# A change to a kernel

A Trainium2 kernel in raw Bass. Each change is traced through the code before it is run; then its result is given, and at the end why.

## The inputs

The reference program's inputs, by name, type and shape:

~~~text
L0_attn_x: float32 [32, 256, 128]
L0_attn_w_qkv: float32 [384, 128]
L0_attn_b_qkv: float32 [384]
L0_attn_w1_write: float32 [64, 128]
L0_attn_w2_write: float32 [64, 128]
L0_attn_w1_read: float32 [64, 128]
L0_attn_w2_read: float32 [64, 128]
L0_attn_w_out: float32 [128, 128]
L0_attn_b_out: float32 [128]
L0_attn_decay_logits: float32 [16]
L0_attn_bias_scale: float32 [16]
L0_ffn_Wg: float32 [128, 8]
L0_ffn_W1: float32 [8, 128, 256]
L0_ffn_W2: float32 [8, 128, 256]
L0_ffn_W3: float32 [8, 256, 128]
L0_c: float32 [32, 128]
L0_wmod: float32 [128, 768]
~~~

## The kernel

This version passes the check below. Parts that the changes do not touch are left out, as marked.

~~~python
import concourse.bass as bass
from concourse import mybir
from contextlib import ExitStack
fp32 = mybir.dt.float32
f32r = mybir.dt.float32r
bf16 = mybir.dt.bfloat16
i32 = mybir.dt.int32
u32 = mybir.dt.uint32
ALU = mybir.AluOpType
ACT = mybir.ActivationFunctionType
AX = mybir.AxisListType
P = 128
NB, T, D = 32, 256, 128
H, DH, PD = 16, 8, 4
NT = T // P
E, HF = 8, 256
NF = 4
NV = DH + 6 + 6
GR = 64
SCALE = float(DH) ** -0.5
EPS = 1e-5
MASK = -1e30
class Signal:
    def __init__(self, sem, per):
        self.sem, self.per = sem, per
def wait(eng, signal, batch, k=None):
    value = batch * signal.per + (signal.per if k is None else k)
    if not isinstance(value, int) or value > 0:
        eng.wait_ge(signal.sem, value)
def settle(eng, settled):
    eng.sem_inc(settled, 1)
JOBS = [
    (0, "k3", 0, 0), (0, "q3", 0, 1),
    (1, "norm", 2, 0), (1, "head1", -1, 1), (1, "line0", 2, 0),
    (2, "k0", 1, 1), (2, "q0", 1, 0), (2, "line1", 2, 1),
    (3, "max1", 0, 0), (3, "attnT", -1, 1), (3, "norm2", -2, 0),
    (4, "k1", 1, 1), (4, "q1", 1, 0), (4, "route", -2, 1),
    (5, "head0", 0, 0), (5, "out", -1, 1), (5, "qkv0", 2, 0),
    (6, "k2", 1, 1), (6, "q2", 1, 0), (6, "res", -1, 1),
    (7, "max0", 1, 0), (7, "qkv1", 2, 1),
]
SPLITS = (1, 2, 4, 5)
BANK = {name: bank for _, name, _, bank in JOBS}
def span(start, count):
    return slice(start, start + count) if isinstance(start, int) else bass.ds(start, count)
def one(batch):
    return span(batch, 1)
def live(batch):
    return not isinstance(batch, int) or 0 <= batch < NB
def before(n, b):
    bank, m = JOBS[n][3], n
    while True:
        m -= 1
        if m < 0:
            m, b = len(JOBS) - 1, b - 1
        if JOBS[m][3] == bank and live(b + JOBS[m][2]):
            return JOBS[m][1], b + JOBS[m][2]
        if isinstance(b, int) and b < -3:
            return None
def iterations(engine, body):
    for b in (-2, -1, 0, 1):
        body(b, b % 2)
    with engine.Fori(1, NB // 2 - 1) as i:
        body(i * 2, 0)
        body(i * 2 + 1, 1)
    for b in (NB - 2, NB - 1, NB, NB + 1):
        body(b, b % 2)
def pair_heads(p):
    g = p % 2
    return g, [(4 * (p // 2) + g + 2 * n, 2 * (p // 2) + n) for n in range(2)]
def build(nc, x, w_qkv, b_qkv, w1_write, w2_write, w1_read, w2_read, w_out, b_out,
          decay_logits, bias_scale, Wg, W1, W2, W3, c, wmod, out):
    with ExitStack() as whole:
        def sb(stack, name, shape, dt=fp32):
            return stack.enter_context(nc.sbuf_tensor(name, shape, dt))
        def sem(name):
            return whole.enter_context(nc.semaphore(name))
        def signal(name, per=1):
            return Signal(sem(name), per)
        x_all = sb(whole, "x_all", [P, NB * NT * D])
        h2_all = sb(whole, "h2_all", [P, NB * T])
        route_w = sb(whole, "route_w", [P, NB * NT * E])
        mod = sb(whole, "mod", [P, 6, NB])
        ident = sb(whole, "ident", [P, P])
        ones = sb(whole, "ones", [P, P])
        attention = whole.enter_context(ExitStack())
        a = lambda name, shape, dt=fp32: sb(attention, name, shape, dt)
        w_proj = a("w_proj", [P, 640])
        w_outT = a("w_outT", [P, P])
        bias_qkv = a("bias_qkv", [P, 3 * D])
        gate_bias = a("gate_bias", [P, NB])
        wg_sb = a("wg_sb", [P, E])
        identb = a("identb", [P, P], bf16)
        identr = a("identr", [P, P], f32r)
        causal = a("causal", [P, P], bf16)
        decay = a("decay", [P, H, P])
        decay_q = a("decay_q", [P, H])
        decay_k = a("decay_k", [P, H])
        bscale = a("bscale", [P, H])
        pick = a("pick", [P, 8, P], f32r)
        keep_f = a("keep_f", [P, 1])
        keep_i = a("keep_i", [P, 1])
        iota8 = a("iota8", [P, E])
        neg_half = a("neg_half", [P, 2 * NT * H])
        setup(nc, ExitStack(), sem, sb, locals())
        attend(nc, whole, attention, sb, sem, signal, locals())
        attention.close()
        experts(nc, whole, sb, sem, signal, locals())
def setup(nc, stack, sem, sb, v):
    x, mod, ident, ones = v["x"], v["mod"], v["ident"], v["ones"]
    w_proj, decay = v["w_proj"], v["decay"]
    with stack:
        s = lambda name, shape, dt=fp32: sb(stack, name, shape, dt)
        wq_raw = s("wq_raw", [P, 3, D])
        wl_raw = s("wl_raw", [PD * H, 4, D])
        wo_raw = s("wo_raw", [P, D])
        c_raw = s("c_raw", [NB, D])
        wmod_sb = s("wmod_sb", [P, 6 * D])
        bout = s("bout", [P, 1])
        logit = s("logit", [P, H])
        az = s("az", [P, H]); ez = s("ez", [P, H]); lz = s("lz", [P, H]); lam = s("lam", [P, H]); lam2 = s("lam2", [P, H])
        silu_c = s("silu_c", [P, NB])
        dist_i = s("dist_i", [P, P], i32); dist = s("dist", [P, P])
        col_i = s("col_i", [P, 1], i32); col = s("col", [P, 1]); rcol = s("rcol", [P, 1])
        e_i = s("e_i", [P, E], i32)
        mask0 = s("mask0", [P, P]); mask1 = s("mask1", [P, P])
        pick0 = s("pick0", [P, 8, P]); pick1 = s("pick1", [P, 8, P])
        kf = [s(f"kf{n}", [P, 1]) for n in range(7)]
        ga_abs = s("ga_abs", [P, 2, NB]); ga_sign = s("ga_sign", [P, 2, NB]); ga_two = s("ga_two", [P, 2, NB])
        tA = stack.enter_context(nc.psum_tensor("tA", [P, 512], fp32))
        tB = stack.enter_context(nc.psum_tensor("tB", [P, 512], fp32))
        tC = stack.enter_context(nc.psum_tensor("tC", [P, 512], fp32))
        ld_w, ld_c, ld_v, ld_x, ld_d = (sem(n) for n in ("ld_w", "ld_c", "ld_v", "ld_x", "ld_d"))
        pool_step, ident_ok, dist_ok, cols_ok = (sem(n) for n in ("pool_step", "ident_ok", "dist_ok", "cols_ok"))
        wT_ok, cT_ok, silu_ok, mod_ok, modded = (sem(n) for n in ("wT_ok", "cT_ok", "silu_ok", "mod_ok", "modded"))
        az_ok, ln_ok, lam_ok, arg_ok, exp_ok = (sem(n) for n in ("az_ok", "ln_ok", "lam_ok", "arg_ok", "exp_ok"))
        dve_step, act_step, setup_done = sem("dve_step"), sem("act_step"), sem("setup_done")
        xd = x.rearrange("b (t p) d -> p (b t) d", p=P)
        with nc.Block() as block:
            @block.sync
            def _(sp):
                sp.dma_start(wq_raw[:], v["w_qkv"].rearrange("(m p) d -> p m d", p=P)).then_inc(ld_w, 16)
                for n, w in enumerate(("w2_write", "w1_read", "w2_read", "w1_write")):
                    sp.dma_start(wl_raw[:, n, :], v[w]).then_inc(ld_w, 16)
                sp.dma_start(wo_raw[:], v["w_out"]).then_inc(ld_w, 16)
                for n in range(8):
                    k = NB * NT // 8
                    sp.dma_start(v["x_all"][:, n * k * D:(n + 1) * k * D].rearrange("p (n d) -> p n d", d=D), xd[:, n * k:(n + 1) * k, :]).then_inc(ld_x, 16)
                sp.wait_ge(ld_x, 128)
            @block.gpsimd
            def _(pool):
                n = [0]
                def step(ins):
                    ins.then_inc(pool_step, 1)
                    n[0] += 1
                    pool.wait_ge(pool_step, n[0])
                step(nc.gpsimd.memset(ident[:], 0.0))
                nc.gpsimd.affine_select(out=ident[:], in_=ident[:], compare_op=ALU.not_equal, fill=1.0, base=0,
                                        pattern=[[-1, P]], channel_multiplier=1).then_inc(ident_ok, 1)
                step(nc.gpsimd.iota(dist_i[:], pattern=[[1, P]], base=0, channel_multiplier=-1))
                nc.gpsimd.tensor_scalar(dist[:], dist_i[:], 0.0, None, ALU.max).then_inc(dist_ok, 1)
                step(nc.gpsimd.iota(col_i[:], pattern=[[0, 1]], base=0, channel_multiplier=1))
                step(nc.gpsimd.tensor_copy(col[:], col_i[:]))
                nc.gpsimd.tensor_scalar(rcol[:], col[:], -1.0, float(P), ALU.mult, ALU.add).then_inc(cols_ok, 1)
                step(nc.gpsimd.iota(e_i[:], pattern=[[1, E]], base=0, channel_multiplier=0))
                nc.gpsimd.tensor_copy(v["iota8"][:], e_i[:])
# ... lines 167 to 194 left out
            def _(pe):
                pe.wait_ge(ident_ok, 1)
                pe.wait_ge(ld_c, 16 * 2)
                nc.tensor.transpose(tC[:, 256:256 + NB], c_raw[:], ident[0:NB, 0:NB]).then_inc(cT_ok, 1)
                pe.wait_ge(ld_w, 16 * 6)
                for m in range(3):
# ... lines 201 to 206 left out
                for m in range(6):
                    last = nc.tensor.matmul(tC[:, m * NB:(m + 1) * NB], wmod_sb[:, m * D:(m + 1) * D], silu_c[:],
                                            start=True, stop=True)
                last.then_inc(mod_ok, 1)
            @block.scalar
            def _(act):
# ... lines 213 to 219 left out
                act.wait_ge(cT_ok, 1)
                nc.scalar.activation(silu_c[:], tC[:, 256:256 + NB], ACT.Silu).then_inc(silu_ok, 1)
                act.wait_ge(az_ok, 1)
                nc.scalar.activation(ez[:], az[:], ACT.Exp, scale=-1.0).then_inc(act_step, 1)
# ... lines 224 to 231 left out
            def _(dve):
                n = [0]
                def step(ins):
                    ins.then_inc(dve_step, 1)
                    n[0] += 1
                    dve.wait_ge(dve_step, n[0])
# ... lines 238 to 261 left out
                dve.wait_ge(mod_ok, 1)
                step(nc.vector.tensor_copy(mod[:], tC[:, 0:6 * NB].rearrange("p (m b) -> p m b", b=NB)))
                for m in (1, 4):
                    nc.vector.tensor_scalar(mod[:, m, :], mod[:, m, :], 1.0, None, ALU.add)
# ... lines 266 to 273 left out
def attend(nc, whole, stack, sb, sem, signal, v):
# ... lines 275 to 277 left out
    with stack.enter_context(ExitStack()):
        a = lambda name, shape, dt=fp32: sb(stack, name, shape, dt)
        KT = [a(f"KT{n}", [P, 8, T], f32r) for n in range(2)]
        QF = [a(f"QF{n}", [P, 8, T], f32r) for n in range(2)]
        QI = [a(f"QI{n}", [P, 8, T], f32r) for n in range(2)]
        VP = [a(f"VP{n}", [P, NT, H, 32]) for n in range(2)]
# ... lines 284 to 303 left out
        hT = a("hT", [P, T + 1])
        mtok = [a(f"mtok{n}", [P, NT, P], f32r) for n in range(2)]
        MT = [a(f"MT{n}", [P, 3 * P], f32r) for n in range(2)]
        tt = [a(f"tt{n}", [P, 2, NT, P]) for n in range(2)]
        PT = [a(f"PT{n}", [P, 2, 3 * P]) for n in range(2)]
# ... lines 309 to 317 left out
        ps = lambda name, shape: stack.enter_context(nc.psum_tensor(name, shape, fp32))
# ... lines 319 to 323 left out
        ready = {j: signal("ready_" + j) for _, j, _, _ in JOBS}
        used = {j: signal("used_" + j) for _, j, _, _ in JOBS}
        zeroed, dve_settled, pool_settled = sem("zeroed"), sem("dve_settled"), sem("pool_settled")
        init = sem("init")
        stats, var, rstd, normed = signal("stats", 2), signal("var"), signal("rstd"), signal("normed")
        stats2, var2, rstd2, normed2 = signal("stats2", 2), signal("var2"), signal("rstd2"), signal("normed2")
        eps1, eps2, centred, centred2 = (signal(n) for n in ("eps1", "eps2", "centred", "centred2"))
        prods, crossed, squares, sums = signal("prods"), signal("crossed"), signal("squares"), signal("sums")
        clamped, halved, guessed = signal("clamped"), signal("halved"), signal("guessed")
        newton_step, rscaled = signal("newton_step", 12), signal("rscaled")
        values, decayed = signal("values"), signal("decayed")
        packed = signal("packed", 2 * NF)
        v_done, h2_kept = signal("v_done"), signal("h2_kept")
        hi_done = signal("hi_done", 2 * NF)
        pre_ready, maxed = signal("pre_ready", 8), signal("maxed", 8)
        inc_ready, weighed = signal("inc_ready", 8), signal("weighed", 8)
        sc_ready, added, exped, pv_ready = (signal(n, 8) for n in ("sc_ready", "added", "exped", "pv_ready"))
        head_out = signal("head_out", 2)
        recip = signal("recip", 2)
        route_step, hot_done = signal("route_step", 4), signal("hot_done")
        gapped, gap_exp, probs, chosen, routed = (signal(n) for n in ("gapped", "gap_exp", "probs", "chosen", "routed"))
        def split_views(k, par, f):
            return (vals[k][par][:, f, :, :, :].rearrange("p t h c -> p (t h) c"),
                    packs[k][:, f, :, :, 0:3 * NV].rearrange("p t h (c v) -> p (t h) c v", c=3))
        with nc.Block() as block:
            @block.tensor
            def _(pe):
                def diagonal(bank_pair, n):
                    return bank_pair[:, n, :].rearrange("p (t k) -> p t k", t=2)[:, :, 0:P]
                def incidences(b, par, p):
                    g, heads = pair_heads(p)
                    rows = slice(GR * g, GR * g + GR)
                    if p % 2 == 0:
                        wait(pe, used[f"q{p // 2}"], b)
                    wait(pe, weighed, b, p)
                    for n, (h, j) in enumerate(heads):
                        for t in range(NT):
                            blk = slice(t * P, (t + 1) * P)
                            last = nc.tensor.matmul(inc[:, n, t, :], KT[par][rows, j, blk], QI[par][rows, j, blk],
                                                    start=True, stop=True)
                    last.then_inc(inc_ready.sem, 1)
                def scores(b, par, p):
                    g, heads = pair_heads(p)
                    rows = slice(GR * g, GR * g + GR)
                    wait(pe, exped, b, p)
                    if p % 4 == 0:
                        wait(pe, used["max0" if p < 4 else "max1"], b)
                    for n, (h, j) in enumerate(heads):
                        nc.tensor.matmul(sc[:, n, 0:T], KT[par][rows, j, 0:P], QF[par][rows, j, :],
                                         start=True, stop=False)
                        nc.tensor.matmul(sc[:, n, T:3 * P], KT[par][rows, j, P:T], QF[par][rows, j, P:T],
                                         start=False, stop=False)
                        nc.tensor.matmul(diagonal(sc, n), causal[:], identb[:].unsqueeze(1).broadcast_to([P, 2, P]),
                                         start=False, stop=False)
                        last = nc.tensor.matmul(sc[:, n, 0:3 * P], pick[rows, h % 8, :], MT[p // 4][rows, :],
                                                start=False, stop=True)
                    last.then_inc(sc_ready.sem, 1)
                def prescores(b, par, p):
                    g, heads = pair_heads(p)
                    rows = slice(GR * g, GR * g + GR)
                    if p % 2 == 0:
                        wait(pe, used[f"k{p // 2}"], b)
                        wait(pe, used[f"q{p // 2}"], b)
                    wait(pe, maxed, b, p)
                    for n, (h, j) in enumerate(heads):
                        nc.tensor.matmul(pre[:, n, 0:P], QF[par][rows, j, 0:P], KT[par][rows, j, 0:P],
                                         start=True, stop=False)
                        nc.tensor.matmul(pre[:, n, P:3 * P], QF[par][rows, j, P:T], KT[par][rows, j, :],
                                         start=False, stop=False)
                        last = nc.tensor.matmul(diagonal(pre, n), identb[:],
                                                causal[:].unsqueeze(1).broadcast_to([P, 2, P]), start=False, stop=True)
                    last.then_inc(pre_ready.sem, 1)
                def values_out(b, par, p):
                    g, heads = pair_heads(p)
                    if p == 0:
                        wait(pe, v_done, b)
                    if p % 4 == 0:
                        wait(pe, head_out, b, p // 4)
                    wait(pe, exped, b, p + 1)
                    for n, (h, j) in enumerate(heads):
                        rows = slice(32 * (h % 4), 32 * (h % 4) + 32)
                        quad = (p % 4) // 2
                        nc.tensor.matmul(pv[rows, quad, :], VP[par][:, 0, h, :], PT[p % 2][:, n, 0:T],
                                         start=True, stop=False)
                        last = nc.tensor.matmul(pv[rows, quad, P:T], VP[par][:, 1, h, :], PT[p % 2][:, n, T:T + P],
                                                start=False, stop=True)
                    last.then_inc(pv_ready.sem, 1)
                def job(n, b, par):
                    _, name, off, bk = JOBS[n]
                    jb = b + off
                    if (was := before(n, b)) is not None:
                        wait(pe, used[was[0]], was[1])
                    B = bank[bk]
                    if name == "norm":
                        wait(pe, normed, jb)
                        for t in range(NT):
                            last = nc.tensor.transpose(B[:, t * P:(t + 1) * P], xhat[:, t, :], ident[:])
                    elif name[:-1] == "qkv":
                        t = int(name[-1])
                        wait(pe, used["norm"], jb)
                        last = nc.tensor.matmul(B[:, 0:384], hT[:, 1 + t * P:1 + (t + 1) * P], w_proj[:, 0:384],
                                                start=True, stop=True)
                    elif name[:-1] == "line":
                        t = int(name[-1])
                        nc.tensor.matmul(B[:, 0:192], hT[:, 1 + t * P:1 + (t + 1) * P], w_proj[:, 384:576],
                                         start=True, stop=True)
                        last = nc.tensor.matmul(B[:, 192:256], hT[:, t * P:(t + 1) * P], w_proj[:, 576:640],
                                                start=True, stop=True)
                    elif name[:-1] in ("k", "q"):
                        f = int(name[-1])
                        wait(pe, packed, jb, 2 * f + (1 if name[0] == "k" else 2))
                        for j in range(2):
                            for t in range(NT):
                                src = packs[name[0]][:, f, t, 2 * j:2 * j + 2, :].rearrange("p h r -> p (h r)")
                                last = nc.tensor.matmul(B[:, (2 * j + t) * P:(2 * j + t + 1) * P], src, identr[:],
                                                        start=True, stop=True)
                    elif name[:-1] == "max":
                        half = int(name[-1])
                        wait(pe, maxed, jb, 4 * half + 4)
                        for n3, t in enumerate((0, 1, 1)):
                            last = nc.tensor.matmul(B[:, n3 * P:(n3 + 1) * P], mtok[half][:, t, :], identr[:],
                                                    start=True, stop=True)
                    elif name[:-1] == "head":
                        wait(pe, head_out, jb, int(name[-1]) + 1)
                        for t in range(NT):
                            for quad in range(2):
                                last = nc.tensor.transpose(B[:, (2 * t + quad) * P:(2 * t + quad + 1) * P],
                                                           headT[:, quad * T + t * P:quad * T + (t + 1) * P], ident[:])
                    elif name == "attnT":
                        wait(pe, used["head1"], jb)
                        for t in range(NT):
                            last = nc.tensor.transpose(B[:, t * P:(t + 1) * P], attn[:, t, :], ident[:])
                    elif name == "out":
                        wait(pe, used["attnT"], jb)
                        last = nc.tensor.matmul(B[:, 0:T], w_outT[:], attnT[:], start=True, stop=True)
                    elif name == "res":
                        wait(pe, used["out"], jb)
                        for t in range(NT):
                            last = nc.tensor.transpose(B[:, t * P:(t + 1) * P], yT[:, t * P:(t + 1) * P], ident[:])
                    elif name == "norm2":
                        wait(pe, normed2, jb)
                        for t in range(NT):
                            last = nc.tensor.transpose(B[:, t * P:(t + 1) * P], xhat2[:, t, :], ident[:])
                    elif name == "route":
                        wait(pe, used["norm2"], jb)
                        for t in range(NT):
                            last = nc.tensor.matmul(B[:, t * E:(t + 1) * E], h2T[:, t * P:(t + 1) * P], v["wg_sb"][:],
                                                    start=True, stop=True)
                    last.then_inc(ready[name].sem, 1)
                def body(b, par):
                    for p in range(8):
                        if p == 0 and live(b) and not live(b - 1):
                            incidences(b, par, 0)
                        if live(b):
                            scores(b, par, p)
                        small = [n for n, (slot, name, off, bk) in enumerate(JOBS) if slot == p and live(b + off)]
                        for n in small[:1]:
                            job(n, b, par)
                        if p < 3 and live(b):
                            prescores(b, par, p + 5)
                        if p >= 3 and live(b + 1):
                            prescores(b + 1, 1 - par, p - 3)
                        for n in small[1:2]:
                            job(n, b, par)
                        if p > 0 and live(b):
                            values_out(b, par, p - 1)
                        if p == 0 and live(b - 1):
                            values_out(b - 1, 1 - par, 7)
                        for n in small[2:]:
                            job(n, b, par)
                        if p < 7 and live(b):
                            incidences(b, par, p + 1)
                        if p == 7 and live(b) and live(b + 1):
                            incidences(b + 1, 1 - par, 0)
                pe.wait_ge(init, 1)
                iterations(pe, body)
            @block.vector
            def _(dve):
                def body(b, par):
                    for p in range(8):
                        if p == 0 and live(b) and not live(b - 1):
                            weigh(b, 0)
                        if live(b):
                            wait(dve, sc_ready, b, p + 1)
                            wait(dve, weighed, b, p + 1)
                            diag = sc[:, :, 0:512].rearrange("p n (t k) -> p n t k", t=2)[:, :, :, 0:P]
                            nc.vector.tensor_tensor(diag, diag, tt[p % 2][:], ALU.add).then_inc(added.sem, 1)
                        if p == 0 and live(b + 2):
                            first_stats(b + 2)
                        pb, pp = (b, p + 5) if p < 3 else (b + 1, p - 3)
                        if live(pb):
                            half, i = pp // 4, 4 * ((pp % 4) // 2) + pp % 2
                            g = pp % 2
                            wait(dve, pre_ready, pb, pp + 1)
                            if pp % 4 == 0:
                                wait(dve, ready[f"max{half}"], pb - 1)
                            at = GR * g + i
                            nc.vector.reduce_max(mtok[half][:, 0, at:at + 3:2], pre[:, :, 0:P], AX.X)
                            nc.vector.reduce_max(mtok[half][:, 1, at:at + 3:2], pre[:, :, P:3 * P], AX.X)\
                              .then_inc(maxed.sem, 1)
                        extras(b, par, p)
                        if p < 7 and live(b):
                            weigh(b, p + 1)
                        if p == 7 and live(b) and live(b + 1):
                            weigh(b + 1, 0)
                def weigh(b, p):
                    h0 = pair_heads(p)[1][0][0]
                    wait(dve, inc_ready, b, p + 1)
                    wait(dve, added, b, p - 1)
                    nc.vector.tensor_tensor(
                        tt[p % 2][:], inc[:], decay[:, h0:h0 + 3:2, :].unsqueeze(2).broadcast_to([P, 2, NT, P]),
                        ALU.mult).then_inc(weighed.sem, 1)
                def first_stats(jb):
                    wait(dve, normed, jb - 1)
                    settle(dve, dve_settled)
                    for t in range(NT):
                        nc.vector.bn_stats(st1[:, t, :], x_all[:, span(jb * T + t * D, D)]).then_inc(stats.sem, 1)
                    wait(dve, stats, jb, 2)
                    wait(dve, rstd, jb - 1)
                    settle(dve, dve_settled)
                    for t in range(NT):
                        last = nc.vector.bn_aggr(mv1[:, t, :], st1[:, t, :])
                    last.then_inc(var.sem, 1)
                def project(jb, par, t):
                    wait(dve, ready[f"qkv{t}"], jb)
                    if t == 0:
                        wait(dve, packed, jb - 2)
                        wait(dve, v_done, jb - 1)
                    B = bank[BANK[f"qkv{t}"]]
                    for n, k in enumerate("qk"):
                        nc.vector.tensor_tensor(
                            vals[k][par][:, :, t, :, 0:DH],
                            B[:, n * D:(n + 1) * D].rearrange("p (f h d) -> p f h d", f=NF, d=DH),
                            bias_qkv[:, n * D:(n + 1) * D].rearrange("p (f h d) -> p f h d", f=NF, d=DH), ALU.add)
                    nc.vector.tensor_tensor(v_stage[:, t, :], B[:, 2 * D:3 * D], bias_qkv[:, 2 * D:3 * D],
                                            ALU.add).then_inc(used[f"qkv{t}"].sem, 1)
                def extras(b, par, p):
                    if p == 1 and live(b - 1):
                        heads_norm(b - 1, 1)
                    if p == 4 and live(b - 2):
                        jb = b - 2
                        wait(dve, ready["route"], jb)
                        B = bank[BANK["route"]]
                        nc.vector.tensor_copy(lg[:], B[:, 0:NT * E].rearrange("p (t e) -> p t e", t=NT))\
                          .then_inc(used["route"].sem, 1)
                    if p == 4 and live(b - 2):
                        jb = b - 2
                        wait(dve, used["route"], jb)
                        settle(dve, dve_settled)
                        for t in range(NT):
                            last = nc.vector.max(top[:, t, :], lg[:, t, :])
                        last.then_inc(route_step.sem, 1)
                        wait(dve, route_step, jb, 1)
                        settle(dve, dve_settled)
                        for t in range(NT):
                            nc.vector.max_index(topi[:, t, :], top[:, t, :], lg[:, t, :])
                        wait(dve, gap_exp, jb - 1)
                        nc.vector.tensor_tensor(gap[:], top[:, :, 1], top[:, :, 0], ALU.subtract).then_inc(gapped.sem, 1)
                        wait(dve, gapped, jb)
                    if p == 5:
                        if live(b + 2):
                            wait(dve, squares, b + 2)
                            wait(dve, clamped, b + 1)
                            nc.vector.reduce_sum(norm_sq[:], square[:].rearrange("p k n c -> p (k n) c"), AX.X)\
                              .then_inc(sums.sem, 1)
                        if live(b):
                            heads_norm(b, 0)
                        if live(b + 2):
                            wait(dve, sums, b + 2)
                            wait(dve, newton_step, b + 1)
                            nc.vector.tensor_scalar(norm_cl[:], norm_sq[:], 1e-24, None, ALU.max)
                            nc.vector.tensor_scalar(norm_half[:], norm_sq[:], 1e-24, -0.5, ALU.max, ALU.mult)\
                              .then_inc(clamped.sem, 1)
                            wait(dve, clamped, b + 2)
                            nc.vector.tensor_scalar(bits[:], norm_cl[:].bitcast(i32), 1, None, ALU.logical_shift_right)\
                              .then_inc(halved.sem, 1)
                            project(b + 2, par, 0)
                            wait(dve, halved, b + 2)
                            nc.vector.tensor_scalar(guess[:], bits[:], -1.0, float(0x5F3759DF), ALU.mult, ALU.add)\
                              .then_inc(guessed.sem, 1)
                    if p == 6 and live(b - 1):
                        jb = b - 1
                        wait(dve, ready["res"], jb)
                        xs = x_all[:, span(jb * T, T)]
                        nc.vector.tensor_tensor(xs, bank[BANK["res"]][:, 0:T], xs, ALU.add).then_inc(used["res"].sem, 1)
                        wait(dve, used["res"], jb)
                        wait(dve, normed2, jb - 1)
                        settle(dve, dve_settled)
                        for t in range(NT):
                            nc.vector.bn_stats(st2[:, t, :], x_all[:, span(jb * T + t * D, D)]).then_inc(stats2.sem, 1)
                        wait(dve, stats2, jb, 2)
                        wait(dve, rstd2, jb - 1)
                        settle(dve, dve_settled)
                        for t in range(NT):
                            last = nc.vector.bn_aggr(mv2[:, t, :], st2[:, t, :])
                        last.then_inc(var2.sem, 1)
                    if p == 6 and live(b - 2):
                        nc.vector.tensor_copy(topf[:], topi[:]).then_inc(chosen.sem, 1)
                        wait(dve, gap_exp, b - 2)
                        nc.vector.tensor_scalar(eg1[:], egap[:], 1.0, None, ALU.add).then_inc(route_step.sem, 1)
                    if p == 7 and live(b + 2):
                        project(b + 2, par, 1)
                    if p == 7 and live(b - 2):
                        jb = b - 2
                        wait(dve, route_step, jb, 2)
                        nc.vector.reciprocal(p12[:, :, 0], eg1[:]).then_inc(route_step.sem, 1)
                        wait(dve, route_step, jb, 3)
                        nc.vector.tensor_tensor(p12[:, :, 1], p12[:, :, 0], egap[:], ALU.mult).then_inc(probs.sem, 1)
                        wait(dve, chosen, jb)
                        wait(dve, probs, jb)
                        nc.vector.tensor_tensor(
                            hot[:], v["iota8"][:].unsqueeze(1).unsqueeze(1).broadcast_to([P, 2, NT, E]),
                            topf[:, :, 0:2].rearrange("p t n -> p n t").unsqueeze(3).broadcast_to([P, 2, NT, E]),
                            ALU.is_equal).then_inc(route_step.sem, 1)
                        wait(dve, route_step, jb, 4)
                        nc.vector.tensor_tensor(
                            hot[:], hot[:], p12[:].rearrange("p t n -> p n t").unsqueeze(3).broadcast_to([P, 2, NT, E]),
                            ALU.mult).then_inc(hot_done.sem, 1)
                        wait(dve, hot_done, jb)
                        nc.vector.tensor_tensor(route_w[:, span(jb * (NT * E), NT * E)],
                                                hot[:, 0].rearrange("p t e -> p (t e)"),
                                                hot[:, 1].rearrange("p t e -> p (t e)"), ALU.add).then_inc(routed.sem, 1)
                def heads_norm(jb, half):
                    wait(dve, ready[f"head{half}"], jb)
                    wait(dve, used[f"head{1 - half}"], jb if half else jb - 1)
                    B = bank[BANK[f"head{half}"]][:, :].rearrange("p (t q r) -> p t q r", t=NT, r=32)
                    nc.vector.reciprocal(rden[:], B[:, :, :, DH]).then_inc(recip.sem, 1)
                    wait(dve, recip, jb, half + 1)
                    if half == 0:
                        wait(dve, ready["attnT"], jb - 1)
                    nc.vector.tensor_tensor(
                        attn[:, :, 64 * half:64 * half + 64].rearrange("p t (q d) -> p t q d", d=DH), B[:, :, :, 0:DH],
                        rden[:].unsqueeze(3).broadcast_to([P, NT, 8, DH]), ALU.mult).then_inc(used[f"head{half}"].sem, 1)
                nc.vector.memset(three_halves[:], 1.5)
                for n in range(2):
                    nc.vector.memset(mtok[n][:].bitcast(fp32), 0.0)
                    nc.vector.memset(VP[n][:], 0.0)
                    nc.vector.memset(vals["k"][n][:, :, 1, :, DH:DH + 6], 0.0)
                    nc.vector.memset(vals["q"][n][:, :, 0, :, DH:DH + 6], 0.0)
                for k in "kq":
                    nc.vector.memset(packs[k][:, :, :, :, 3 * NV:GR].bitcast(fp32), 0.0)
                nc.vector.memset(hT[:, 0:1], 0.0).then_inc(zeroed, 1)
                dve.wait_ge(zeroed, 1)
                for n in range(2):
                    last = nc.vector.memset(VP[n][:, :, :, DH:DH + 1], 1.0)
                last.then_inc(init, 1)
                dve.wait_ge(init, 1)
                iterations(dve, body)
            @block.scalar
            def _(act):
                def evacuate(name, b, par):
                    B = bank[BANK[name]]
                    wait(act, ready[name], b)
                    done = used[name].sem
                    if name == "norm":
                        nc.scalar.activation(hT[:, 1:T + 1], B[:, 0:T], ACT.Identity, bias=mod[:, 0, one(b)],
                                             scale=mod[:, 1, one(b)]).then_inc(done, 1)
                    elif name[:-1] == "line":
                        t = int(name[-1])
                        if t == 0:
                            wait(act, prods, b - 1)
                        nc.scalar.activation(lines[:, t, :], B[:, 0:256], ACT.Copy).then_inc(done, 1)
                    elif name[:-1] == "k":
                        f = int(name[-1])
                        nc.scalar.activation(KT[par][:, 2 * f:2 * f + 2, :],
                                             B[:, :].rearrange("p (j t) -> p j t", j=2), ACT.Copy).then_inc(done, 1)
                    elif name[:-1] == "q":
                        f = int(name[-1])
                        src = B[:, :].rearrange("p (j t) -> p j t", j=2)
                        nc.scalar.activation(QF[par][:, 2 * f:2 * f + 2, :], src, ACT.Copy, scale=v["keep_f"][:])
                        nc.scalar.activation(QI[par][:, 2 * f:2 * f + 2, :], src, ACT.Copy,
                                             scale=v["keep_i"][:]).then_inc(done, 1)
                    elif name[:-1] == "max":
                        half = int(name[-1])
                        wait(act, sc_ready, b - 1, 4 * half + 4)
                        nc.scalar.activation(MT[half][:], B[:, 0:3 * P], ACT.Copy, scale=-1.0).then_inc(done, 1)
                    elif name == "attnT":
                        nc.scalar.activation(attnT[:], B[:, 0:T], ACT.Copy).then_inc(done, 1)
                    elif name == "out":
                        wait(act, ready["res"], b - 1)
                        nc.scalar.activation(yT[:], B[:, 0:T], ACT.Identity, bias=v["gate_bias"][:, one(b)],
                                             scale=mod[:, 2, one(b)]).then_inc(done, 1)
                    elif name == "norm2":
                        wait(act, ready["route"], b - 1)
                        wait(act, h2_kept, b - 1)
                        nc.scalar.activation(h2T[:], B[:, 0:T], ACT.Identity, bias=mod[:, 3, one(b)],
                                             scale=mod[:, 4, one(b)]).then_inc(done, 1)
                def split_high(jb, par, f):
                    if f == 0:
                        wait(act, decayed, jb)
                        wait(act, used["qkv1"], jb)
                    for n, k in enumerate("kq"):
                        wait(act, ready[f"{k}{f}"], jb - 1)
                        src, dst = split_views(k, par, f)
                        high = slice(0, 2) if k == "k" else slice(0, 3, 2)
                        nc.scalar.activation(dst[:, :, high, :], src.unsqueeze(2).broadcast_to([P, NT * 4, 2, NV]),
                                             ACT.Copy).then_inc(hi_done.sem, 1)
                def heads_out(jb, half):
                    wait(act, pv_ready, jb, 4 * half + 4)
                    wait(act, ready[f"head{1 - half}"], jb if half else jb - 1)
                    nc.scalar.activation(headT[:], pv[:, :, :].rearrange("p q t -> p (q t)"),
                                         ACT.Copy).then_inc(head_out.sem, 1)
                def body(b, par):
                    for p in range(8):
                        small = [(name, off) for slot, name, off, bk in JOBS if slot == p and live(b + off)]
                        for n in range(3):
                            if n == 2 and p == 0 and live(b - 1):
                                heads_out(b - 1, 1)
                            if n == 2 and p == 4 and live(b):
                                heads_out(b, 0)
                            if n < len(small):
                                name, off = small[n]
                                if name[:-1] not in ("qkv", "head") and name not in ("res", "route"):
                                    evacuate(name, b + off, (par + off) % 2)
                            if n == 0 and live(b):
                                wait(act, added, b, p + 1)
                                wait(act, pv_ready, b, p - 1)
                                nc.scalar.activation(PT[p % 2][:], sc[:, :, 0:3 * P], ACT.Exp).then_inc(exped.sem, 1)
                        if p in SPLITS and live(b + 1):
                            split_high(b + 1, 1 - par, SPLITS.index(p))
                        if p == 1 and live(b + 1):
                            wait(act, used["qkv1"], b + 1)
                            wait(act, pv_ready, b - 1)
                            nc.scalar.activation(VP[1 - par][:, :, :, 0:DH].rearrange("p t h d -> p (t h) d"),
                                                 v_stage[:].rearrange("p t (h d) -> p (t h) d", d=DH),
                                                 ACT.Copy).then_inc(v_done.sem, 1)
                        if p == 4 and live(b + 2):
                            wait(act, crossed, b + 2)
                            wait(act, sums, b + 1)
                            nc.scalar.activation(square[:], cross[:], ACT.Square).then_inc(squares.sem, 1)
                        if p == 5 and live(b - 2):
                            wait(act, gapped, b - 2)
                            wait(act, probs, b - 3)
                            nc.scalar.activation(egap[:], gap[:], ACT.Exp).then_inc(gap_exp.sem, 1)
# ... lines 758 to 760 left out
            def _(pool):
                def body(b, par):
                    for p in range(8):
                        if p == 0 and live(b + 2):
                            inverse_std(b + 2, var, mv1, ve1, eps1, rs1, rstd)
                            normalise(b + 2, rstd, mv1, rs1, xhat, centred, normed, ready["norm"])
                        if p == 0 and live(b - 2):
                            inverse_std(b - 2, var2, mv2, ve2, eps2, rs2, rstd2)
                            normalise(b - 2, rstd2, mv2, rs2, xhat2, centred2, normed2, ready["norm2"])
                        if p == 4 and live(b + 2):
                            cross_products(b + 2)
                        if p in SPLITS and live(b + 1):
                            split_rest(b + 1, 1 - par, SPLITS.index(p))
                        if p == 4 and live(b - 2):
                            wait(pool, used["norm2"], b - 2)
                            nc.gpsimd.tensor_copy(h2_all[:, span((b - 2) * T, T)], h2T[:]).then_inc(h2_kept.sem, 1)
                        if p == 2 and live(b + 2):
                            products(b + 2)
                        if p == 6 and live(b + 2):
                            inverse_norms(b + 2)
                        if p == 6 and live(b + 2):
                            line_values(b + 2, par)
                def inverse_std(jb, var, mv, ve, eps_done, rs, done):
                    wait(pool, var, jb)
                    settle(pool, pool_settled)
                    nc.gpsimd.tensor_scalar(ve[:], mv[:, :, 1], EPS, None, ALU.add).then_inc(eps_done.sem, 1)
                    wait(pool, eps_done, jb)
                    wait(pool, normed if done is rstd else normed2, jb - 1)
                    nc.gpsimd.tensor_tensor(rs[:], ve[:], v["neg_half"][:, 0:NT], ALU.pow).then_inc(done.sem, 1)
                def normalise(jb, rstd, mv, rs, xhat, centred, done, read):
                    each = [P, NT, D]
                    wait(pool, read, jb - 1)
                    nc.gpsimd.tensor_tensor(xhat[:], x_all[:, span(jb * T, T)].rearrange("p (t d) -> p t d", t=NT),
                                            mv[:, :, 0:1].broadcast_to(each), ALU.subtract).then_inc(centred.sem, 1)
                    wait(pool, rstd, jb)
                    wait(pool, centred, jb)
                    nc.gpsimd.tensor_tensor(xhat[:], xhat[:], rs[:].unsqueeze(2).broadcast_to(each), ALU.mult)\
                      .then_inc(done.sem, 1)
                def products(jb):
                    wait(pool, used["line1"], jb)
                    wait(pool, crossed, jb - 1)
                    col = {k: lines[:, :, 64 * k:64 * k + 64].rearrange("p t (h i) -> p t h i", i=PD) for k in range(4)}
# ... lines 803 to 812 left out
                def cross_products(jb):
                    wait(pool, prods, jb)
                    wait(pool, squares, jb - 1)
                    wait(pool, values, jb - 1)
                    nc.gpsimd.tensor_tensor(cross[:, 0], prod[0][:, 0], prod[1][:, 0], ALU.subtract)
                    parts = [t[:, 1, :, :].rearrange("p n (a c) -> p n a c", a=2) for t in (*prod, cross)]
                    nc.gpsimd.tensor_tensor(parts[2][:, :, :, 0:3:2], parts[1][:, :, :, 0:3:2], parts[0][:, :, :, 0:3:2],
                                            ALU.subtract)
                    nc.gpsimd.tensor_tensor(parts[2][:, :, :, 1], parts[0][:, :, :, 1], parts[1][:, :, :, 1],
                                            ALU.subtract).then_inc(crossed.sem, 1)
# ... lines 823 to 852 left out
                def split_rest(jb, par, f):
                    for n, k in enumerate("kq"):
                        src, dst = split_views(k, par, f)
                        wait(pool, hi_done, jb, 2 * f + n + 1)
                        nc.gpsimd.tensor_tensor(dst[:, :, 2 if k == "k" else 1, :], src, dst[:, :, 0, :].bitcast(fp32),
                                                ALU.subtract).then_inc(packed.sem, 1)
                pool.wait_ge(init, 1)
                iterations(pool, body)
def experts(nc, whole, sb, sem, signal, v):
    C, NC, TC = 512, NB * T // 512, 4
    x_all, h2_all, route_w, mod, ident = v["x_all"], v["h2_all"], v["route_w"], v["mod"], v["ident"]
    with whole.enter_context(ExitStack()) as stack:
# ... lines 865 to 878 left out
        ps = lambda name, shape: stack.enter_context(nc.psum_tensor(name, shape, fp32))
# ... lines 880 to 888 left out
        scaled, summed, stored = signal("scaled"), signal("summed"), signal("stored", 16)
        def chunks(engine, body):
            for n in (0, 1):
                body(n, n)
            with engine.Fori(1, NC // 2 - 1) as i:
                body(i * 2, 0)
                body(i * 2 + 1, 1)
            for n in (NC - 2, NC - 1):
                body(n, n % 2)
        def last_chunk(ch):
            return isinstance(ch, int) and ch == NC - 1
        def first_chunk(ch):
            return isinstance(ch, int) and ch == 0
        outd = v["out"].rearrange("b (t p) d -> p (b t) d", p=P)
        with nc.Block() as block:
            @block.sync
            def _(sp):
                for n, w in enumerate(("W1", "W2")):
                    sp.dma_start(raw[n][:].rearrange("p (e h) -> p e h", e=E), v[w].rearrange("e d h -> d e h"))\
                      .then_inc(w_loaded, 16)
                sp.dma_start(w3[:], v["W3"].rearrange("e (m p) d -> p (e m) d", p=P)).then_inc(w3_loaded, 16)
                def body(ch, par):
                    wait(sp, summed, ch)
                    wait(sp, stored, ch - 1)
                    sp.dma_start(outd[:, span(ch * TC, TC), :], result[par][:].rearrange("p (t d) -> p t d", t=TC))\
                      .then_inc(stored.sem, 16)
                chunks(sp, body)
                wait(sp, stored, NC - 1)
            @block.tensor
            def _(pe):
                def down(ch, e):
                    wait(pe, hidden, ch, 2 * e + 2)
                    wait(pe, y_added, ch, e - 1)
                    for t in range(TC):
                        for m in range(2):
                            last = nc.tensor.matmul(y[e % 2][:, t, :], hid[e % 2][m][:, t * P:(t + 1) * P],
                                                    w3[:, 2 * e + m, :], start=(m == 0), stop=(m == 1))
                    last.then_inc(y_ready.sem, 1)
                def body(ch, par):
                    wait(pe, x_low, ch)
                    for e in range(E):
                        for m in range(2):
                            n = 2 * e + m
                            wait(pe, hidden, ch, n - 1)
                            cols = slice(n * P, (n + 1) * P)
                            for k in range(2):
                                for q, (w, xx) in enumerate(((w_hi, x_hi), (w_hi, x_lo), (w_lo, x_hi))):
                                    last = nc.tensor.matmul(up[m][k][:], w[k][:, cols], xx[par][:],
                                                            start=(q == 0), stop=(q == 2))
                            last.then_inc(up_ready.sem, 1)
                            if m == 0:
                                if e > 0:
                                    down(ch, e - 1)
                                elif not first_chunk(ch):
                                    down(ch - 1, E - 1)
                        if e == 2:
                            wait(pe, diag_ready, ch)
                            wait(pe, gate_done, ch - 1)
                            nc.tensor.matmul(gate_ps[:, 0:2 * D], v["ones"][:],
                                             diag[par][:].rearrange("p b d -> p (b d)"), start=True, stop=True)\
                              .then_inc(gate_ready.sem, 1)
# ... lines 950 to 955 left out
                def split(ch, par):
                    wait(act, up_ready, ch - 2)
                    nc.scalar.activation(x_hi[par][:], h2_all[:, span(ch * C, C)], ACT.Copy).then_inc(x_high.sem, 1)
                def body(ch, par):
                    for e in range(E):
                        for m in range(2):
                            n = 2 * e + m
                            wait(act, up_ready, ch, n + 1)
                            wait(act, hidden, ch, n - 1)
                            nc.scalar.activation(act_u[m][:], up[m][0][:], ACT.Silu).then_inc(silued.sem, 1)
                        if e == 2:
                            wait(act, gate_ready, ch)
                            wait(act, scaled, ch - 2)
                            nc.scalar.activation(gate[par][:].rearrange("p b d -> p (b d)"), gate_ps[:, 0:2 * D],
                                                 ACT.Copy).then_inc(gate_done.sem, 1)
                        if e == 3 and not last_chunk(ch):
                            split(ch + 1, 1 - par)
# ... lines 973 to 979 left out
                def split(ch, par):
                    wait(dve, x_high, ch)
                    nc.vector.tensor_tensor(x_lo[par][:], h2_all[:, span(ch * C, C)], x_hi[par][:].bitcast(fp32),
                                            ALU.subtract).then_inc(x_low.sem, 1)
# ... lines 984 to 998 left out
                def body(ch, par):
                    for e in range(E):
                        for m in range(2):
                            n = 2 * e + m
                            wait(dve, silued, ch, n + 1)
                            wait(dve, y_ready, ch, e - 1)
                            nc.vector.tensor_tensor(hid[e % 2][m][:], act_u[m][:], up[m][1][:], ALU.mult)\
                              .then_inc(hidden.sem, 1)
                        if e > 0:
                            accumulate(ch, par, e - 1)
                        elif not first_chunk(ch):
                            accumulate(ch - 1, 1 - par, E - 1)
                        if e == 3 and not last_chunk(ch):
                            split(ch + 1, 1 - par)
# ... lines 1013 to 1021 left out
                def finish(ch, par):
                    wait(pool, y_added, ch)
                    wait(pool, gate_done, ch)
                    wait(pool, summed, ch - 1)
                    nc.gpsimd.tensor_tensor(
                        gated[:].rearrange("p (b t d) -> p b t d", b=2, t=NT),
                        acc[par][:].rearrange("p (b t) d -> p b t d", b=2),
                        gate[par][:].unsqueeze(2).broadcast_to([P, 2, NT, D]), ALU.mult).then_inc(scaled.sem, 1)
                    wait(pool, scaled, ch)
                    wait(pool, stored, ch - 2)
                    nc.gpsimd.tensor_tensor(result[par][:], gated[:], x_all[:, span(ch * C, C)], ALU.add)\
                      .then_inc(summed.sem, 1)
                def body(ch, par):
                    wait(pool, gate_ready, ch - 2)
                    for n in range(2):
                        last = nc.gpsimd.tensor_tensor(diag[par][:, n, :], ident[:], mod[:, 5, one(ch * 2 + n)].broadcast_to([P, D]), ALU.mult)
                    last.then_inc(diag_ready.sem, 1)
                    if not first_chunk(ch):
                        finish(ch - 1, 1 - par)
                chunks(pool, body)
                finish(NC - 1, (NC - 1) % 2)
_INS = ["x", "w_qkv", "b_qkv", "w1_write", "w2_write", "w1_read", "w2_read", "w_out", "b_out", "decay_logits", "bias_scale"]
_INS = ["L0_attn_" + n for n in _INS] + ["L0_ffn_Wg", "L0_ffn_W1", "L0_ffn_W2", "L0_ffn_W3", "L0_c", "L0_wmod"]
def kernel(**inputs):
    import numpy as _np
    import concourse.bacc as _bacc
    from concourse import mybir as _mybir
    from concourse.bass_utils import run_bass_kernel_spmd as _run
    nc = _bacc.Bacc("TRN2", target_bir_lowering=False, num_devices=1)
    arrays, args = {}, []
    for name in _INS:
        arr = _np.ascontiguousarray(inputs[name])
        arrays[f"in_{name}"] = arr
        args.append(nc.dram_tensor(f"in_{name}", arr.shape, _mybir.dt.from_np(arr.dtype), kind="ExternalInput").ap())
    out = nc.dram_tensor("out", (NB, T, D), _mybir.dt.float32, kind="ExternalOutput").ap()
# ... lines 1057 to 1059 left out
~~~

## The check

Each version is built for the chip and then run in the instruction-level simulator with its race detector on. The run must end, and the outputs must be finite and agree with the reference within bounds. A version can fail by a data race, a semaphore race, a deadlock, NaN or inf, wrong values, a read of memory that it has not written, or a refusal by the build. The simulator fills memory that was never written with NaN and refuses most reads of bytes that still belong to an earlier tile.

## Change 1, to the kernel above

~~~diff
--- before.py
+++ after.py
@@ -31,7 +31,7 @@
     eng.sem_inc(settled, 1)
 JOBS = [
     (0, "k3", 0, 0), (0, "q3", 0, 1),
-    (1, "norm", 2, 0), (1, "head1", -1, 1), (1, "line0", 2, 0),
+    (1, "head1", -1, 0), (1, "norm", 2, 1), (1, "line0", 2, 0),
     (2, "k0", 1, 1), (2, "q0", 1, 0), (2, "line1", 2, 1),
     (3, "max1", 0, 0), (3, "attnT", -1, 1), (3, "norm2", -2, 0),
     (4, "k1", 1, 1), (4, "q1", 1, 0), (4, "route", -2, 1),
@@ -58,12 +58,12 @@
         if isinstance(b, int) and b < -3:
             return None
 def iterations(engine, body):
-    for b in (-2, -1, 0, 1):
+    for b in range(-2, 4):
         body(b, b % 2)
-    with engine.Fori(1, NB // 2 - 1) as i:
+    with engine.Fori(2, NB // 2 - 1) as i:
         body(i * 2, 0)
         body(i * 2 + 1, 1)
-    for b in (NB - 2, NB - 1, NB, NB + 1):
+    for b in range(NB - 2, NB + 3):
         body(b, b % 2)
 def pair_heads(p):
     g = p % 2
@@ -623,8 +623,8 @@
                         nc.vector.tensor_scalar(eg1[:], egap[:], 1.0, None, ALU.add).then_inc(route_step.sem, 1)
                     if p == 7 and live(b + 2):
                         project(b + 2, par, 1)
-                    if p == 7 and live(b - 2):
-                        jb = b - 2
+                    if p == 3 and live(b - 3):
+                        jb = b - 3
                         wait(dve, route_step, jb, 2)
                         nc.vector.reciprocal(p12[:, :, 0], eg1[:]).then_inc(route_step.sem, 1)
                         wait(dve, route_step, jb, 3)
~~~

### Trace

1. The diff, hunk by hunk.
- `JOBS`, slot 1: "head1" now comes first on bank 0, "norm" second on bank 1, and "line0" stays third on bank 0. This touches the two PSUM job banks, the partner that `before` returns, `BANK`, and the evacuation order on ACT.
- `iterations`: the prologue is b = -2..3, the loop is i = 2..14 (b = 4..29), and the epilogue is b = 30..34.
- DVE `extras`: the last routing block moves from p == 7 with jb = b-2 to p == 3 with jb = b-3. It touches eg1, p12, egap, topf, hot, route_w, `route_step`, `probs`, `hot_done` and `routed`.

2. Loop bounds. Does every b occur once with the right parity? -2..3, then 4..29 as `body(i * 2, 0)` and `body(i * 2 + 1, 1)`, then 30..34: yes. The moved block needs jb 0..31, that is b = 3..34; b = 3 is in the prologue as an integer, and b = 34 gives jb = 31. At b = 34 no job is live (offset -2 gives 32), so the other engines do nothing. Coverage is complete.

3. Does `route_step` (4 per batch) still rise in order? Body b, p == 3 adds steps 3 and 4 of b-3, for a total of 4(b-3)+4 = 4(b-2). Then p == 4 adds step 1 of b-2, and `wait(dve, route_step, jb, 1)` asks for 4(b-2)+1. p == 6 adds step 2. At b = 3, p == 3, the count is 2 from jb = 0, and `wait(dve, route_step, jb, 2)` is met. The order holds.

4. Are operands overwritten before the later block reads them? ACT rewrites egap in body b, p == 5, after `wait(act, probs, b - 3)`, and `probs` for b-3 rises at DVE p == 3 of the same body. That neither races nor stalls. topf and eg1 are rewritten at p == 6 of the same body, after the p == 3 reads on the same engine, whose results are waited on through `route_step`. The move closes.

5. Bank partners after the swap. head1 (bank 0) waits for `used["k3"]`; norm (bank 1) for `used["q3"]`; line0 (bank 0) now meets head1 first in `before`, so it waits for `used["head1"]` of b-1. k0 (bank 1) waits for `used["norm"]`. The banks themselves stay protected.

6. Is line0's data still protected? Its branch is `nc.tensor.matmul(B[:, 0:192], hT[:, 1 + t * P:1 + (t + 1) * P], ...)`, with no wait of its own. hT[:, 1:T+1] is written by ACT in `evacuate("norm")`, whose completion is `used["norm"]`. The qkv jobs name that wait themselves; line0 had it only because norm was the job before it on bank 0. That wait is now gone.

7. First trip, b = -2. head1 (jb = -3) is not live; the live jobs at slot 1 are norm and line0, both jb = 0. For line0, `before` skips norm (bank 1) and head1 (not live), finds no live bank-0 job back through b = -3, and returns None. PE issues two transposes into bank 1 and then line0's matmuls, with no wait between. ACT starts only on `ready["norm"]`, then writes hT. PE's read and ACT's write of hT[:, 1:129] are unordered.

8. Can another wait order them on a middle trip, b = 10? PE issues head1 (jb = 9), a prescore, norm (jb = 12), then `values_out(b, par, 0)`, which waits for `exped` count 1 of batch 10. That exp is the p = 0 one, ahead of the norm evacuation in ACT's queue. line0 then waits for `used["head1"]` of 9, raised by DVE's `heads_norm`, which does not wait for norm. Nothing closes the race here. The Trainium skill's overview says engines run in parallel and synchronise only through semaphores.

9. Remaining hT readers: line1 comes after k0 on PE, and k0 waits for `used["norm"]`; qkv waits by name. Only line0 is exposed. No stall appears: head1 needs `head_out`, issued by ACT at p == 0, and DVE's `heads_norm` at p == 1 needs nothing from line0. The omitted bodies of `products` and `line_values` do not affect this.

10. Weighing. The hT race is met on the first body, on every schedule. At b = -2 the read may also see unwritten or old bytes, but that is the same missing order. The routing move and the new bounds hold. The forecast is a data race between PE's line0 read and ACT's norm write of hT.

Verdict before the run: it fails with a data race (chance of passing: 3 in 100).

### Result

The version failed with a data race.

~~~text
RaceCondition: Single-core race (core 0)
WRITE(hT) without proper synchronization with prior op READ(hT) which is PE instruction #18, but this WRITE is only synchronized with PE instructions through #17.
Prior Instruction I-264 :  PE Matmult out=[dt.float32@bank0_set:[[512, 128], [1, 192]]] in=[dt.float32@w_proj_set+384:[[640, 128], [1, 192]], dt.float32@hT_set+1:[[257, 128], [1, 128]]] start_tensor_calc=True stop_tensor_calc=True tile_size=(128, 128) tile_position=(0, 0) 
Current Instruction I-4407 : ACT Activation wait:S[ready_norm]>=1 out=[dt.float32@hT_set+1:[[257, 128], [1, 256]]] in=[dt.float32@bank1_set:[[512, 128], [1, 256]], dt.float32@mod_set:[[192, 128], [1, 1]], dt.float32@mod_set+32:[[192, 128], [1, 1]], 0] func=ActivationFunctionType.Identity  update:S[used_norm]++1
~~~

## Trying a fix

Steps 6 to 8 found it: the WRITE is ACT's `norm` evacuation of `hT`, ordered only through PE #17; the prior READ, PE #18, is `line0`'s matmul. The `JOBS` swap removed its bank wait, so `line` must name `used["norm"]` itself.

~~~diff
--- before.py
+++ after.py
@@ -426,4 +426,5 @@
                     elif name[:-1] == "line":
                         t = int(name[-1])
+                        wait(pe, used["norm"], jb)
                         nc.tensor.matmul(B[:, 0:192], hT[:, 1 + t * P:1 + (t + 1) * P], w_proj[:, 384:576],
                                          start=True, stop=True)
~~~

Both `line` jobs now read `hT` after the evacuation of the same batch, and the next evacuation follows a later PE `norm`. The wait should not deadlock: PE issues `norm` and the scores that ACT's p = 1 exponential needs before `line0`, and DVE needs nothing from `line0`. Bank chains and routing counts recount correctly. A hidden fault in the new bank order or the moved routing block is the remaining risk, and it looks small. Chance of passing: 90 in 100.

The patched version passed the check.

The pass confirms that the missing wait was the only fault the check finds here; the patched version was not run on a chip. The patch cures the fault. It gives up the overlap of `line0`'s matmuls with ACT's `norm` evacuation, which the first kernel did not allow either. For `line1` the wait adds no order, since PE has by then waited for the same count. The new bank order, bounds and routing move all stay.

## Why change 1 failed

The deciding rule is in the code: each reader of a shared buffer must be ordered after its writer, here by its own wait or by an earlier one on the same engine. Before the change "norm" was the job before "line0" on its bank, so `wait(pe, used[was[0]], was[1])` also ordered the reads of `hT`. A chip has the same hazard: line0 could multiply unwritten or older `hT` (not run).

The trace in hindsight. The real cause was reached, decided by steps 6 and 7; the result confirms the pair, the buffer and the first job involved.

Step 9 is false for the first trip: "line1 comes after k0 on PE, and k0 waits for `used["norm"]`". At b = -2 k0 has jb = -1 and is not live; there line1's own `before` skips k0 and returns norm, jb 0. Its conclusion that only line0 is exposed stands.

The bounds (-2..3, 4..29, 30..34) and the `route_step` count of 2 at b = 3 recount correctly. The patched version keeps the moved routing block, and it passes this check together with the new bounds and bank order; no run tested the move alone. Step 9's remark that the omitted bodies of `products` and `line_values` do not matter cannot be checked from the printed lines; the passing run agrees with it.

To carry over. When jobs move between PSUM banks and waits derive from the previous user of the bank, list what each derived wait also ordered, such as an SBUF buffer written by that job's evacuation, and check that every reader is still ordered after that write, by a wait of its own or through another wait, including trips where a partner job is not live.
